# A change to a kernel

A Trainium2 kernel in raw Bass. Each change is traced through the code before it is run; then its result is given, and at the end why.

## The inputs

The reference program's inputs, by name, type and shape:

~~~text
x: float32 [2, 128, 256]
ctx_1024: float32 [2, 2048, 128]
mask_BxS2_bf1: bool [2, 2048]
L0_xattn_Wq: float32 [256, 2048]
L0_xattn_Wk: float32 [128, 1024]
L0_xattn_Wv: float32 [128, 1024]
L0_xattn_Wo: float32 [2048, 256]
L0_attn_w_q: float32 [256, 2048]
L0_attn_w_kv: float32 [256, 1024]
L0_attn_w_dense: float32 [2048, 256]
L0_ffn_gate_w: float32 [256, 16]
L0_ffn_expert_bias: float32 [16]
L0_ffn_shared_gate_w: float32 [256, 128]
L0_ffn_shared_up_w: float32 [256, 128]
L0_ffn_shared_down_w: float32 [128, 256]
L0_ffn_experts_gate_up: float32 [16, 256, 256]
L0_ffn_experts_down: float32 [16, 128, 256]
~~~

## The kernel

This version passes the check below. Parts that the changes do not touch are left out, as marked.

~~~python
from contextlib import ExitStack
import concourse.bass as bass
from concourse import mybir
ALU = mybir.AluOpType
ACT = mybir.ActivationFunctionType
AX = mybir.AxisListType
F32 = mybir.dt.float32
F32R = mybir.dt.float32r
U8 = mybir.dt.uint8
BF16 = mybir.dt.bfloat16
P = 128
NEG = -1e38
FAR = 3e38
EPS = 1e-5
def after(eng, sem, value):
    if not isinstance(value, int) or value > 0:
        eng.wait_ge(sem, value)
def later(g):
    return not isinstance(g, int) or g > 0
def perceiver_layer(nc, x, ctx_tokens, key_mask, xq_w, xk_w, xv_w, xo_w, sq_w, skv_w, sd_w,
                    gate_w, expert_bias, sh_gate_w, sh_up_w, sh_down_w, ex_gu_w, ex_down_w, out):
    B, T, H = x.shape
    _, KEYS, VIS = ctx_tokens.shape
    assert B == 2 and T == P and VIS == P and H == 2 * P
    HB = H // P
    XH = xq_w.shape[1] // P
    G = xk_w.shape[1] // P
    J = XH // G
    NBLK = KEYS // P
    CH = 512
    NCH = KEYS // CH
    SCALE = float(P) ** -0.5
    SH = sq_w.shape[1] // P
    R = skv_w.shape[1] // (2 * P)
# ... lines 35 to 39 left out
    QD = 4
    LN = P // QD
    PAIR = 2 * CH
# ... lines 43 to 60 left out
    with ExitStack() as stack:
        def sb(name, shape, dt=F32):
            return stack.enter_context(nc.sbuf_tensor(name, shape, dt))
        def sem(name):
            return stack.enter_context(nc.semaphore(name))
        resid = sb("resid", [P, B, H])
        xn = sb("xn", [P, B, H])
        xnT_hi = sb("xnT_hi", [P, HB, B * T], F32R)
        xnT_lo = sb("xnT_lo", [P, HB, B * T], F32R)
        ones = sb("ones", [P, CH])
        ident = sb("ident", [P, P])
# ... lines 72 to 76 left out
        ctxT_hi = sb("ctxT_hi", [P, B, KEYS], F32R)
        ctxT_lo = sb("ctxT_lo", [P, B, KEYS], F32R)
        mask_bias = sb("mask_bias", [P, B, KEYS], BF16)
        probs = sb("probs", [P, J, KEYS])
        blocks0 = sb("blocks0", [P, QD * J * NBLK * LN])
        with nc.sbuf_tensor("first_pT", [P, J, NBLK, P], F32) as first:
# ... lines 83 to 85 left out
        wq = sb("wq", [P, HB, J * P])
        wq_hi = sb("wq_hi", [P, HB, J * P], F32R)
        wq_lo = sb("wq_lo", [P, HB, J * P], F32R)
        wk = sb("wk", [P, P])
# ... lines 90 to 93 left out
        wkT_hi, wkT_lo = sb("wkT_hi", [P, P], F32R), sb("wkT_lo", [P, P], F32R)
        qT_hi, qT_lo = sb("qT_hi", [P, B * J * T], F32R), sb("qT_lo", [P, B * J * T], F32R)
        qk_hi = sb("qk_hi", [P, B, J, T], F32R)
        qk_lo = sb("qk_lo", [P, B, J, T], F32R)
# ... lines 98 to 103 left out
        lowest = sb("lowest", [P, B, J, 2])
        den = sb("den", [P, B, J])
        rden = sb("rden", [P, B, J])
        some_key = sb("some_key", [P, B, 1])
        gatew = sb("gatew", [P, HB, E])
        bias_b = sb("bias_b", [P, 1, E])
        rank = sb("rank", [P, 1, E])
        route = sb("route", [P, 7, B, E])
# ... lines 112 to 117 stand in the diff
        wq2_b = ctx_raw[:, 3072:4096]
        wkv2 = blocks0[:, 1024:1536]
        wd2 = blocks0[:, 1536:2560]
        parts_hi = ctxT_hi[:].rearrange("p b k -> p (b k)")
        parts_lo = ctxT_lo[:].rearrange("p b k -> p (b k)")
# ... lines 123 to 126 left out
        wk2_hi, wk2_lo = (v[:, 1024:1280].rearrange("p (k e) -> p k e", k=HB) for v in (parts_hi, parts_lo))
        wk2 = wkv2.rearrange("p (k s e) -> p k s e", k=HB, s=2)[:, :, 0, :]
# ... lines 129 to 154 left out
        pair = [stack.enter_context(nc.psum_tensor(f"pair{i}", [P, PAIR], F32)) for i in range(2)]
        rest_banks = [stack.enter_context(nc.psum_tensor(f"bank{i}", [P, CH], F32)) for i in range(4, 8)]
        bank = [pair[i // 2][:, i % 2 * CH:(i % 2 + 1) * CH] for i in range(4)] + [v[:] for v in rest_banks]
        X_BANK = bank[0:2]
        O_BANK = [bank[4][:, p * J * T:(p + 1) * J * T] for p in range(B)]
        O_FINAL = bank[3][:, 0:J * T]
        YO_BANK, WQK_BANK, Q_BANK = bank[5], bank[6], bank[7]
# ... lines 162 to 164 left out
        TURN_BANK = [bank[i] for i in (7, 6, 0, 1, 7, 6, 0, 1)]
# ... lines 166 to 178 left out
        ld_ctx = [sem(f"ld_ctx{i}") for i in range(B * NCH)]
        ld_mask = [sem(f"ld_mask{b}") for b in range(B)]
        ld_wq, ld_wk, ld_wv, ld_wo = sem("ld_wq"), sem("ld_wk"), sem("ld_wv"), sem("ld_wo")
        consts = sem("consts")
        mask_ready = sem("mask_ready")
        ln_stat, ln_pow, xn_ready = sem("ln_stat"), sem("ln_pow"), sem("xn_ready")
        xnT_psum, xnT_hi_ready, xnT_ready = sem("xnT_psum"), sem("xnT_hi_ready"), sem("xnT_ready")
        xnT_whole = sem("xnT_whole")
        wq_hi_ready, wq_ready = sem("wq_hi_ready"), sem("wq_ready")
        ctxT_psum, ctxT_hi_ready, ctxT_lo_ready = sem("ctxT_psum"), sem("ctxT_hi_ready"), sem("ctxT_lo_ready")
# ... lines 189 to 191 left out
        wkT_psum, wkT_hi_ready, wkT_ready = sem("wkT_psum"), sem("wkT_hi_ready"), sem("wkT_ready")
        q_psum, q_hi_ready, q_ready = sem("q_psum"), sem("q_hi_ready"), sem("q_ready")
        qk_psum, qk_hi_ready, qk_lo_ready = sem("qk_psum"), sem("qk_hi_ready"), sem("qk_lo_ready")
        scores, masked, exps, turned = sem("scores"), sem("masked"), sem("exps"), sem("turned")
        landed = [sem(f"landed{b}") for b in range(B)]
        pT_hi_ready, pT_lo_ready = sem("pT_hi_ready"), sem("pT_lo_ready")
        final_psum, final_hi_ready, final_lo_ready = sem("final_psum"), sem("final_hi_ready"), sem("final_lo_ready")
# ... lines 199 to 204 stand in the diff
        ld_wq2, ld_wkv2, ld_wd2 = [sem(f"ld_wq2_{i}") for i in range(2)], sem("ld_wkv2"), sem("ld_wd2")
        ld_wd2_last, wd2_last_hi_ready = sem("ld_wd2_last"), sem("wd2_last_hi_ready")
        wq2_hi_ready, wk2_hi_ready, wd2_hi_ready = sem("wq2_hi_ready"), sem("wk2_hi_ready"), sem("wd2_hi_ready")
# ... lines 208 to 230 left out
                          blocks[p][LN * a:LN * (a + 1), q]).then_inc(landed[p], 16)
        block = stack.enter_context(nc.Block())
        @block.sync
# ... lines 234 to 243 stand in the diff
                sp.dma_start(wv[:], xv_v[g]).then_inc(ld_wv, 16)
                sp.dma_start(wo[:], xo_v[g]).then_inc(ld_wo, 16)
            def load_mask(p):
                b = 1 - p
                sp.dma_start(mask8[:, p, :], key_mask[b:b + 1, :].broadcast_to([P, KEYS])).then_inc(ld_mask[p], 16)
            def load_ctx(c):
                p, k = divmod(c, NCH)
                sp.dma_start(ctx_raw[:, c * CH:(c + 1) * CH],
                             ctx_v[1 - p, :, k * CH:(k + 1) * CH]).then_inc(ld_ctx[c], 16)
# ... lines 253 to 263 left out
            sp.dma_start(gatew[:], gate_w.rearrange("(k p) e -> p k e", p=P)).then_inc(ld_gate, 16)
            sp.dma_start(bias_b[:, 0, :], expert_bias.rearrange("(a e) -> a e", a=1).broadcast_to([P, E])
                         ).then_inc(ld_gate, 16)
            def move_blocks(g, p):
                after(sp, av, 4 * (2 * g + p - 1))
                sp.wait_ge(turned, 2 * (2 * g + p) + 2)
# ... lines 270 to 290 left out
            def load_q(r):
                after(sp, wq2_ready, r - 1)
                sp.dma_start(wq2_of[r % 2][0].rearrange("p (k e) -> p k e", k=HB), sq_v[r]).then_inc(ld_wq2[r % 2], 16)
# ... lines 294 to 299 left out
            def load_d(r):
                if isinstance(r, int) and r == R - 1:
                    sp.wait_ge(wq2_ready, R - 1)
                    dst, done = wq2, ld_wd2_last
                else:
                    after(sp, wd2_ready, r)
                    dst, done = wd2, ld_wd2
                sp.dma_start(dst.rearrange("p (h n) -> p h n", h=HR), sd_v[r]).then_inc(done, 16)
            sp.wait_ge(landed[1], 256 * (G - 1))
# ... lines 309 to 311 left out
            sp.wait_ge(landed[0], 256 * (G - 1))
            load_q(1)
            sp.dma_start(ring_gu[:, 0, :, 0:F], sh_gate_w.rearrange("(k p) f -> p k f", p=P)).then_inc(ld_gu[0], 16)
            sp.dma_start(ring_gu[:, 0, :, F:2 * F], sh_up_w.rearrange("(k p) f -> p k f", p=P)).then_inc(ld_gu[0], 16)
            sp.dma_start(ring_dn[:, 0, :], sh_down_w).then_inc(ld_dn[0], 16)
            for m in range(1, RING):
                sp.dma_start(ring_gu[:, m], exgu_v[m - 1]).then_inc(ld_gu[m], 16)
                sp.dma_start(ring_dn[:, m, :], ex_down_w[m - 1]).then_inc(ld_dn[m], 16)
# ... lines 320 to 325 left out
            def load_expert(i, s):
                m = RING * i + s
                sp.wait_ge(gu_ready, m - RING + 1)
                sp.dma_start(ring_gu[:, s], exgu_v[m - 1]).then_inc(ld_gu[s], 16)
                sp.wait_ge(dn_ready, m - RING + 1)
                sp.dma_start(ring_dn[:, s, :], ex_down_w[m - 1]).then_inc(ld_dn[s], 16)
# ... lines 332 to 335 left out
            for b in range(B):
                sp.wait_ge(added3, B * E + b + 1)
                sp.dma_start(out_v[:, b, :], resid[:, b, :]).then_inc(stored, 16)
            sp.wait_ge(stored, 16 * B)
        @block.gpsimd
        def _(pool):
            pool.memset(ident[:], 0.0).then_inc(consts, 1)
# ... lines 343 to 347 left out
            pool.affine_select(out=ident[:], in_=ident[:], compare_op=ALU.not_equal, fill=1.0, base=0,
                               pattern=[[-1, P]], channel_multiplier=1).then_inc(consts, 1)
            pool.affine_select(out=causal[:], in_=causal[:], compare_op=ALU.is_ge, fill=NEG, base=0,
                               pattern=[[-1, P]], channel_multiplier=1).then_inc(consts, 1)
# ... lines 352 to 363 stand in the diff
                    (wv_hi, wv_lo), (wo_hi, wo_lo))
                pool.wait_ge(wv_hi_ready, g + 1)
                rest(v[1][:], wv[:], v[0][:], wv_ready)
# ... lines 367 to 372 left out
            def beats(g, wq_on):
                for c in range(4):
                    rest_p(2 * (g - 1), 0, c)
                if wq_on:
                    rest_wq(g + 2)
# ... lines 378 to 380 left out
            def ctx_rest(b):
                pool.wait_ge(ctx_hi_ready, NCH * (b + 1))
                rest(ctx_lo[:, b].rearrange("p i d -> p (i d)"), ctx_raw[:, b * KEYS:(b + 1) * KEYS],
                     ctx_hi[:, b].rearrange("p i d -> p (i d)"), ctx_lo_ready)
            def mask(b):
                pool.wait_ge(ld_mask[b], 16)
                for k in range(NCH):
# ... lines 388 to 397 stand in the diff
            ctx_rest(0)
            rest_wq(2)
            ctx_rest(1)
            rest_o(0)
            rest_wq(3)
# ... lines 403 to 433 left out
            pool.wait_ge(xn_ready, B + 1)
# ... lines 435 to 457 left out
            def split_down(first):
                pool.wait_ge(dn_hi_ready, RING)
                two = slice(first, first + 2)
                pool.tensor_tensor(dn_lo[:, two], ring_dn[:, two], dn_hi[:, two].bitcast(F32),
                                   ALU.subtract).then_inc(dn_ready, 2)
# ... lines 463 to 472 left out
        def _(pe):
            def product(dst, w, x, start, stop):
                pe.matmul(dst, w[1], x[0], start=start, stop=False)
                pe.matmul(dst, w[0], x[1], start=False, stop=False)
                return pe.matmul(dst, w[0], x[0], start=False, stop=stop)
            def ctx_chunk(c):
                p, k = divmod(c, NCH)
                pe.wait_ge(ld_ctx[c], 16)
                if c >= 4:
                    pe.wait_ge(ctxT_lo_ready, c - 1)
                for i in range(4):
                    blk = p * NBLK + 4 * k + i
# ... lines 485 to 501 stand in the diff
                                   (wq_hi[:, k, cols], wq_lo[:, k, cols]),
                                   [v[:, k, :].rearrange("p (b t) -> p b t", b=B) for v in (xnT_hi, xnT_lo)],
                                   k == 0, k == HB - 1)
# ... lines 505 to 512 stand in the diff
                if m % 4 == 0:
                    pe.wait_ge(qk_hi_ready, 2 * g + p + 1)
                    pe.wait_ge(qk_lo_ready, 2 * g + p + 1)
                after(pe, masked, BEATS * g + m - 1)
                for i in range(2):
                    keys = slice((2 * h + i) * CH, (2 * h + i + 1) * CH)
                    dst = bank[2 * (m % 2) + i]
                    last = product(dst, (qk_hi[:, p, j], qk_lo[:, p, j]), (ctxT_hi[:, p, keys], ctxT_lo[:, p, keys]),
                                   True, True)
                last.then_inc(scores, 1)
            def attend(u, p, c):
                pe.wait_ge(pT_lo_ready, 4 * (u - 1) + c + 1)
                dst = O_BANK[p].rearrange("p (j q t) -> p j q t", j=J, q=QD)
                for i in range(4):
                    blk = 4 * c + i
                    last = product(dst, (ctx_hi[:, p, blk], ctx_lo[:, p, blk]),
                                   (hi_block(c, i), lo_block(p, blk)), blk == 0, blk == NBLK - 1)
                last.then_inc(av, 1)
# ... lines 531 to 537 left out
            def out_project(n, g):
                w = (wq_hi, wq_lo) if isinstance(g, int) and g == G - 1 else (wo_hi, wo_lo)
                pe.wait_ge(wo_ready, g + 1)
                pe.wait_ge(yT_ready, n + 1)
                for j in range(J):
                    rows = slice(j * T, (j + 1) * T)
                    last = product(YO_BANK[:, j * H:(j + 1) * H], (yT_hi[:, rows], yT_lo[:, rows]),
                                   (w[0][:, j], w[1][:, j]), True, True)
                last.then_inc(out_psum, 1)
            def beat(g, m, fold_on, out_on, y_on):
# ... lines 548 to 568 left out
                if out_on and m == 3:
                    out_project(2 * (g - 2) + 1, g - 2)
                if y_on and m == 7:
                    out_project(2 * (g - 1), g - 1)
# ... lines 573 to 579 stand in the diff
                if f == 1:
                    pe.wait_ge(qk_lo_ready, 2)
                if f in (2, 3):
                    pe.wait_ge(ctxT_lo_ready, NCH + f + 1)
                if f >= 4:
                    pe.wait_ge(first_ready, (1, 2, 4, 3)[f - 4])
                for i in range(4):
# ... lines 587 to 619 stand in the diff
            pe.wait_ge(ctxT_lo_ready, NCH + 2)
            score(0, 4)
            turn_first(2)
            turn_first(3)
            pe.wait_ge(ctxT_lo_ready, 2 * NCH)
            score(0, 5)
            turn_first(4)
            turn_first(5)
            score(0, 6)
# ... lines 629 to 631 left out
            q_project(1, 0)
            q_project(1, 1)
# ... lines 634 to 657 stand in the diff
            attend(1, 1, 1)
            with pe.Fori(2, G - 1) as g:
                for m in range(BEATS):
                    beat(g, m, True, True, True)
            def turn_final(f):
# ... lines 663 to 668 left out
                for i in range(4):
                    cols = slice((4 * c + i) * P, (4 * c + i + 1) * P)
                    last = pe.transpose(TURN_BANK[f][:, i * P:(i + 1) * P], probs[:, j, cols], ident[:])
                last.then_inc(final_psum, 1)
            def attend_final(c):
                pe.wait_ge(final_lo_ready, 4 + c + 1)
                dst = O_FINAL.rearrange("p (j t) -> p j t", j=J)
                for i in range(4):
                    blk = 4 * c + i
                    last = product(dst, (ctx_hi[:, 1, blk], ctx_lo[:, 1, blk]),
                                   (ctxT_hi[:, :, blk * P:(blk + 1) * P], ctxT_lo[:, :, blk * P:(blk + 1) * P]),
                                   blk == 0, blk == NBLK - 1)
                last.then_inc(final_av, 1)
# ... lines 682 to 689 left out
            QA, QB, KV, D_BANK = bank[0], bank[1], bank[2], bank[7]
            SC, PC = bank[3:5], bank[5:7]
# ... lines 692 to 695 left out
            def query(r, head, cols, done):
                dst, h = (QA, QB)[head // 2], head % 2
                _, hi, lo = wq2_of[r % 2]
                for k in range(HB):
                    at = (k * HR + head) * P
                    last = product(dst[:, h * B * T + cols.start:h * B * T + cols.stop],
                                   (hi[:, at:at + P], lo[:, at:at + P]),
                                   [v[:, cols] for v in XT[k]], k == 0, k == HB - 1)
                if h == 1:
                    last.then_inc(done, 1)
            def queries2(r, cols):
                pe.wait_ge(wq2_ready, r + 1)
                for head in range(HR):
                    query(r, head, cols, (qa_psum, qb_psum)[head // 2])
            def keys_values2(r, cols, done):
                pe.wait_ge(wk2_ready, r + 1)
                pe.wait_ge(wv2_ready, r + 1)
                after(pe, v2_ready, r)
                for k in range(HB):
# ... lines 715 to 721 stand in the diff
                                         wv2[:, k], start=(k == 0), stop=(k == HB - 1))
                last.then_inc(done, 1)
# ... lines 724 to 734 left out
            def dense2(r):
                pe.wait_ge(wd2_ready, r + 1)
                for b in range(B):
                    pe.wait_ge(c2_ready, 2 * r + b + 1)
                    for h in range(HR):
                        cols = slice(h * P, (h + 1) * P)
# ... lines 741 to 744 left out
            def dense_end(r, b):
# ... lines 746 to 748 left out
                for h in range(HR):
                    cols = slice(h * P, (h + 1) * P)
# ... lines 751 to 755 left out
            def turn2(r, b):
                pe.wait_ge(s2_probs, 2 * r + b + 1)
                dst = TURN2_LAST[b] if isinstance(r, int) and r == R - 1 else PC[b]
# ... lines 759 to 809 left out
            pe.wait_ge(xnT_ready, B + 1)
# ... lines 811 to 821 left out
            pe.wait_ge(xnT_ready, 2 * B)
# ... lines 823 to 835 left out
            pe.wait_ge(xnT_ready, 3 * B)
            def gate_up(i, s):
# ... lines 838 to 840 left out
                for half in range(2):
                    for k in range(HB):
                        at = (2 * k + half) * F
                        mm = product(GU[s % 2][:, half * B * T:(half + 1) * B * T],
                                     (gu_hi[:, s, at:at + F], gu_lo[:, s, at:at + F]), XT[k], k == 0, k == HB - 1)
                mm.then_inc(gu_psum, 1)
            def down(i, s):
# ... lines 848 to 850 left out
                after(pe, added3, B * (m - (RING if isinstance(m, int) else 2) + 1))
                for b in range(B):
                    rows = slice(b * T, (b + 1) * T)
                    mm = product(DWN[s][:, b * H:(b + 1) * H], (hT_hi[:, s, rows], hT_lo[:, s, rows]),
                                 (dn_hi[:, s], dn_lo[:, s]), True, True)
# ... lines 856 to 862 stand in the diff
            mm.then_inc(logits, 1)
            gate_up(0, 0)
# ... lines 865 to 884 left out
        def _(act):
            act.preload_act_table(ACT.Exp)
            def ctx_chunk(c):
                b, k = divmod(c, NCH)
                act.wait_ge(ctxT_psum, c + 1)
                act.activation(ctxT_hi[:, b, k * CH:(k + 1) * CH], CTX_BANK[c][:], ACT.Copy).then_inc(ctxT_hi_ready, 1)
            def ctx_round(c):
                b, k = divmod(c, NCH)
                act.wait_ge(ld_ctx[c], 16)
                act.activation(ctx_hi[:, b, 4 * k:4 * k + 4].rearrange("p i d -> p (i d)"),
                               ctx_raw[:, c * CH:(c + 1) * CH], ACT.Copy).then_inc(ctx_hi_ready, 1)
            def xnT_copy(b, n, src):
                act.wait_ge(xnT_psum, B * n + b + 1)
                rows = src[:, 0:HB * P].rearrange("p (k t) -> p k t", k=HB)
                act.activation(xnT_hi[:, :, b * T:(b + 1) * T], rows, ACT.Copy).then_inc(xnT_hi_ready, 1)
                return rows
            def xnT_copy_whole(b, n, rows):
# ... lines 902 to 923 stand in the diff
                if isinstance(g, int) and g == G - 1:
                    act.wait_ge(qk_psum, G)
                    v, o = wkT_hi, wq_hi
                else:
                    after(act, out_psum, 2 * g)
                    v, o = wv_hi, wo_hi
                act.wait_ge(ld_wv, 16 * (g + 1))
                act.activation(v[:], wv[:], ACT.Copy).then_inc(wv_hi_ready, 1)
                act.wait_ge(ld_wo, 16 * (g + 1))
                act.activation(o[:], wo[:], ACT.Copy).then_inc(wo_hi_ready, 1)
            def exp_row(g, row):
                p, j = row // J, row % J
                act.wait_ge(masked, BEATS * g + 2 * row + 2)
                act.activation(probs[:, j], probs[:, j], ACT.Exp, bias=lowest[:, p, j, 1:2], scale=-1.0,
                               accum_out=den[:, p, j:j + 1]).then_inc(exps, 1)
            def p_round(g, p, c):
# ... lines 940 to 943 left out
                act.activation(hi_slot(c), chunk(p, c).bitcast(F32), ACT.Copy).then_inc(pT_hi_ready, 1)
            def oT_copy(n, src, p, done, count):
# ... lines 946 to 948 left out
                act.activation(oT_hi[:], src, ACT.Copy, scale=some_key[:, p]).then_inc(oT_hi_ready, 1)
            def yT_copy(n):
                act.wait_ge(y_psum, n + 1)
                act.activation(yT_hi[:], YO_BANK[:, 0:J * T], ACT.Copy).then_inc(yT_hi_ready, 1)
            def oT_unit(u, p):
                oT_copy(u, O_BANK[p], p, av, 4 * (u + 1))
            def group(g, wq_on, fold_on, out_on, last=False):
# ... lines 956 to 981 left out
                if not last:
                    exp_row(g, 3)
            def final_hi(f):
                act.wait_ge(final_psum, f + 1)
                act.activation(turned_block(f, 0), TURN_BANK[f], ACT.Copy).then_inc(final_hi_ready, 1)
            def copy_first(f):
                j, c = f // 4, f % 4
                if c == 3:
                    act.wait_ge(turned, j + 1)
                else:
# ... lines 992 to 1015 stand in the diff
            ctx_chunk(7)
            copy_first(1)
            exp_row(0, 1)
            for f in range(2, 6):
                copy_first(f)
            exp_row(0, 2)
            copy_first(6)
            copy_first(7)
# ... lines 1024 to 1045 stand in the diff
            p_round(0, 1, 3)
            exp_row(1, 3)
            with act.Fori(2, G - 2) as g:
                group(g, True, True, True)
            group(G - 2, False, True, True)
            group(G - 1, False, False, True, last=True)
# ... lines 1052 to 1054 left out
            exp_row(G - 1, 3)
# ... lines 1056 to 1065 left out
            act.activation(wq2_hi, wq2, ACT.Copy).then_inc(wq2_hi_ready, 1)
            act.wait_ge(ld_wkv2, 32)
            act.activation(wk2_hi, wk2, ACT.Copy).then_inc(wk2_hi_ready, 1)
            act.activation(wv2, wv2_raw, ACT.Copy).then_inc(wv2_ready, 1)
            yT_copy(LAST - 1)
            act.wait_ge(ld_wd2, 16)
            act.activation(wd2_hi, wd2, ACT.Copy).then_inc(wd2_hi_ready, 1)
            act.wait_ge(ld_wq2[1], 16)
            act.activation(wq2_b_hi, wq2_b, ACT.Copy).then_inc(wq2_hi_ready, 1)
            QA, KV, PC = bank[0], bank[2], bank[5:7]
            def q_half(cols):
                return QA[:].rearrange("p (h t) -> p h t", h=2)[:, :, cols]
            def copy_q(r):
                after(act, s2_psum, 2 * r)
                act.wait_ge(qa_psum, r + 1)
                act.activation(q2T[:, 0:2].rearrange("p h t -> p (h t)"), QA[:], ACT.Copy).then_inc(qa_ready, 1)
            def copy_k(r):
                act.wait_ge(kv2_psum, r + 1)
                act.activation(k2T, KV[:, 0:B * T], ACT.Copy).then_inc(k2_ready, 1)
# ... lines 1085 to 1089 left out
            def copy_c(r, b):
                after(act, c2_ready, 2 * (r - 1) + b + 1)
                act.wait_ge(c2_psum, 2 * r + b + 1)
                act.activation(c2_hi[:, b], PC[b][:], ACT.Copy).then_inc(c2_hi_ready, 1)
# ... lines 1094 to 1133 left out
            act.activation(q2T[:, 0:2, T:2 * T], q_half(slice(T, 2 * T)), ACT.Copy).then_inc(qa_ready, 1)
            exps2(0, 0)
            act.wait_ge(kv2_psum, 1)
            act.activation(k2T[:, T:2 * T], KV[:, T:2 * T], ACT.Copy).then_inc(k2_ready, 1)
# ... lines 1138 to 1151 left out
            def round_gu(m, s, fill):
                act.wait_ge(gu_psum, m - RING + 1)
                act.wait_ge(ld_gu[s], fill)
                act.activation(gu_hi[:, s], ring_gu[:, s].rearrange("p k f -> p (k f)"),
                               ACT.Copy).then_inc(gu_hi_ready, 1)
            def round_dn(m, s, fill):
                act.wait_ge(down_psum, m - RING + 1)
                act.wait_ge(ld_dn[s], fill)
                act.activation(dn_hi[:, s], ring_dn[:, s], ACT.Copy).then_inc(dn_hi_ready, 1)
            def unit(i, s, gu_on, dn_on):
# ... lines 1162 to 1167 left out
                act.activation(hT_hi[:, s], hT[:, s % 2], ACT.Copy).then_inc(h_hi_ready, 1)
# ... lines 1169 to 1176 left out
            for s in range(RING):
                unit(E // RING - 1, s, s < 2, s < RING - 1)
            silu(E, 0)
# ... lines 1180 to 1193 stand in the diff
            def xnT_rest(b, n, src):
                dve.wait_ge(xnT_hi_ready, B * n + b + 1)
                dve.tensor_tensor(xnT_lo[:, :, b * T:(b + 1) * T], src[:, 0:HB * P].rearrange("p (k t) -> p k t", k=HB),
                                  xnT_hi[:, :, b * T:(b + 1) * T].bitcast(F32), ALU.subtract).then_inc(xnT_ready, 1)
            def ctx_chunk(c):
                b, k = divmod(c, NCH)
                dve.wait_ge(ctxT_hi_ready, c + 1)
                cols = slice(k * CH, (k + 1) * CH)
                dve.tensor_tensor(ctxT_lo[:, b, cols], CTX_BANK[c][:], ctxT_hi[:, b, cols].bitcast(F32),
                                  ALU.subtract).then_inc(ctxT_lo_ready, 1)
            def fold_rest(g, p):
                b = 1 - p
                dve.wait_ge(qk_hi_ready, 2 * g + p + 1)
                dve.tensor_tensor(qk_lo[:, p].rearrange("p j t -> p (j t)"), WQK_BANK[:, b * J * T:(b + 1) * J * T],
                                  qk_hi[:, p].bitcast(F32).rearrange("p j t -> p (j t)"),
                                  ALU.subtract).then_inc(qk_lo_ready, 1)
            def rest_of(lo, src, hi, hi_ready, count, ready):
# ... lines 1211 to 1219 stand in the diff
                dve.reciprocal(rden[:, p], den[:, p]).then_inc(rden_step, 1)
            def any_key(p):
                dve.wait_ge(masked, 4 * p + 2)
                dve.tensor_scalar(some_key[:, p], lowest[:, p, 0, 1:2], NOKEY, None,
                                  ALU.is_lt).then_inc(some_key_ready, 1)
            def mask_pair(g, m):
                def count(v):
                    return v if isinstance(v, int) else dve.to_reg(v)
                M = BEATS * g + m
                p, j, h = m // 4, m // 2 % 2, m % 2
                scored, free = count(M + 1), count(M if h else 4 * g + m // 2 - 1)
                if not isinstance(g, int):
                    dve.wait_ge(mask_ready, B * NCH)
                if h:
                    dve.wait_ge(masked, free)
                else:
                    after(dve, turned, free)
                dve.wait_ge(scores, scored)
                keys = slice(h * PAIR, (h + 1) * PAIR)
                dve.tensor_tensor_reduce(out=probs[:, j, keys], in0=pair[m % 2][:], in1=mask_bias[:, p, keys],
                                         scale=-SCALE, scalar=lowest[:, p, j, 0:1] if h else FAR,
                                         op0=ALU.add, op1=ALU.min,
                                         accum_out=lowest[:, p, j, h:h + 1]).then_inc(masked, 1)
            def turn(g, row):
# ... lines 1244 to 1247 left out
                dve.transpose(blocks[p][:, :, j].rearrange("p q k t -> p k q t"),
                              probs[:, j].rearrange("p (k q t) -> p k q t", q=QD, t=LN)).then_inc(turned, 1)
            def oT_rest(n, src, p):
                dve.wait_ge(oT_hi_ready, n + 1)
                dve.scalar_tensor_tensor(oT_lo[:], src, some_key[:, p], oT_hi[:].bitcast(F32),
                                         ALU.mult, ALU.subtract).then_inc(oT_ready, 1)
            def yT_rest(n):
                rest_of(yT_lo, YO_BANK, yT_hi, yT_hi_ready, n, yT_ready)
# ... lines 1256 to 1296 left out
            def final_lo(f):
                dve.wait_ge(final_hi_ready, f + 1)
                dve.tensor_tensor(turned_block(f, 1), TURN_BANK[f], turned_block(f, 0).bitcast(F32),
                                  ALU.subtract).then_inc(final_lo_ready, 1)
            QB, KV, D_BANK = bank[1], bank[2], bank[7]
            SC, PC = bank[3:5], bank[5:7]
            def first_qb(b, done, count, ready):
                cols = slice(b * T, (b + 1) * T)
                dve.wait_ge(done, count)
                dve.tensor_copy(q2T[:, 2:4, cols],
                                QB[:].rearrange("p (h t) -> p h t", h=2)[:, :, cols]).then_inc(ready, 1)
# ... lines 1308 to 1323 left out
            def round_kv(r):
                after(dve, kv2_psum, r)
                dve.wait_ge(ld_wkv2, 32 * (r + 1))
                round_to(wk2_hi, wk2, wk2_hi_ready)
                dve.tensor_copy(wv2, wv2_raw).then_inc(wv2_ready, 1)
            def round_d(r):
                after(dve, d2_psum, r)
# ... lines 1331 to 1355 stand in the diff
            ctx_chunk(6)
            ctx_chunk(7)
            any_key(0)
            dve.wait_ge(mask_ready, NCH + 2)
            mask_pair(0, 4)
            dve.wait_ge(mask_ready, B * NCH)
            mask_pair(0, 5)
            any_key(1)
            mask_pair(0, 6)
# ... lines 1365 to 1380 stand in the diff
            dve.wait_ge(ctx_lo_ready, B)
# ... lines 1382 to 1391 stand in the diff
            mask_pair(1, 7)
            turn(1, 2)
# ... lines 1394 to 1396 left out
            group(G - 1, False, True, last=True)
# ... lines 1398 to 1433 left out
            def rest_c(r):
                for b in range(B):
                    dve.wait_ge(c2_hi_ready, 2 * r + b + 1)
                    dve.tensor_tensor(c2_lo[:, b], PC[b][:], c2_hi[:, b].bitcast(F32),
                                      ALU.subtract).then_inc(c2_ready, 1)
# ... lines 1439 to 1589 left out
~~~

## The check

Each version is built for the chip and then run in the instruction-level simulator with its race detector on. The run must end, and the outputs must be finite and agree with the reference within bounds. A version can fail by a data race, a semaphore race, a deadlock, NaN or inf, wrong values, a read of memory that it has not written, or a refusal by the build. The simulator fills memory that was never written with NaN and refuses most reads of bytes that still belong to an earlier tile. The race detector takes semaphore waits and drains, with what follows from them, as order. Queue order serves between TensorE's matmuls and transposes, except in the row-tile case below; on another engine it does not order a compute instruction's write after an earlier compute instruction's read, whatever the distance. It also counts as data races, when nothing orders them, two engines on one PSUM bank and 32-partition quadrant, reads included; two matmuls from different row tiles of one tiling mode into one bank and quadrant; and two Pool instructions in which different Q7 cores both read or both write the same 16 partitions, the cores being counted from each operand's start partition. A wait on an engine's compute instruction covers its earlier compute instructions. Most reads of SBUF or PSUM bytes last written under another tensor's name are refused, padding included.

## Change 1, to the kernel above

~~~diff
--- before.py
+++ after.py
@@ -112,6 +112,8 @@
         r1 = sb("r1", [P, 6, B, 1])
         sc = route[:, 0]
         xnT = ones[:].rearrange("p (k t) -> p k t", k=HB)
+        q0 = probs[:, 1, 0:B * J * T]
+        wkT0 = probs[:, 1, B * J * T:B * J * T + P]
         mask8 = blocks0[:, 0:B * KEYS // 4].bitcast(U8).rearrange("p (b k) -> p b k", b=B)
         blocks = [v.rearrange("p (q j k t) -> p q j k t", q=QD, j=J, k=NBLK) for v in (ctx_raw[:], blocks0[:])]
         wq2 = blocks0[:, 0:1024]
@@ -199,6 +201,9 @@
         av, final_av = sem("av"), sem("final_av")
         rden_step, some_key_ready = sem("rden_step"), sem("some_key_ready")
         first_psum, first_ready = sem("first_psum"), sem("first_ready")
+        q0_psum = [sem(f"q0_psum{b}") for b in range(B)]
+        q0_ready = [sem(f"q0_ready{b}") for b in range(B)]
+        wkT0_psum, wkT0_ready, qk0_psum = sem("wkT0_psum"), sem("wkT0_ready"), sem("qk0_psum")
         oT_hi_ready, oT_ready, y_psum, yT_hi_ready, yT_ready, out_psum, added = (
             sem("oT_hi_ready"), sem("oT_ready"), sem("y_psum"), sem("yT_hi_ready"), sem("yT_ready"),
             sem("out_psum"), sem("added"))
@@ -234,10 +239,16 @@
         def _(sp):
             sp.dma_start(resid[:], x_v).then_inc(ld_x, 16)
             def load_wq(g):
-                after(sp, wq_ready, g)
+                if isinstance(g, int) and g == 1:
+                    sp.wait_ge(q0_psum[0], 1)
+                elif not isinstance(g, int) or g:
+                    sp.wait_ge(wq_ready, g - 1)
                 sp.dma_start(wq[:], xq_v[g]).then_inc(ld_wq, 16)
             def load_wk(g):
-                after(sp, wkT_psum, g)
+                if isinstance(g, int) and g == 1:
+                    sp.wait_ge(wkT0_psum, 1)
+                elif not isinstance(g, int) or g:
+                    sp.wait_ge(wkT_psum, g - 1)
                 sp.dma_start(wk[:], xk_v[g]).then_inc(ld_wk, 16)
             def load_o(g):
                 after(sp, wo_ready, g)
@@ -352,12 +363,12 @@
             pool.memset(ones[:], 1.0).then_inc(consts, 1)
             pool.wait_ge(consts, 7)
             def power(b, n):
-                pool.wait_ge(ln_stat, 3 * (B * n + b + 1))
+                pool.wait_ge(ln_stat, 3 * (B * n + (b if n else 1 - b) + 1))
                 pool.tensor_tensor(rstd[:, b], var_eps[:, b], minus_half[:], ALU.pow).then_inc(ln_pow, 1)
             def rest(dst, src, hi, ready):
                 pool.tensor_tensor(dst, src, hi.bitcast(F32), ALU.subtract).then_inc(ready, 1)
             def rest_wq(g):
-                pool.wait_ge(wq_hi_ready, g + 1)
+                pool.wait_ge(wq_hi_ready, g)
                 rest(wq_lo[:], wq[:], wq_hi[:], wq_ready)
             def rest_o(g):
                 v, o = ((wkT_hi, wkT_lo), (wq_hi, wq_lo)) if isinstance(g, int) and g == G - 1 else (
@@ -388,10 +399,8 @@
                     pool.tensor_scalar(mask_bias[:, b, k * CH:(k + 1) * CH].rearrange("p (i q) -> p i q", q=P),
                                        mask8[:, b].rearrange("p (q i) -> p i q", i=NBLK)[:, 4 * k:4 * k + 4, :],
                                        -1.0, -NEG, ALU.add, ALU.mult).then_inc(mask_ready, 1)
+            power(1, 0)
             power(0, 0)
-            power(1, 0)
-            pool.wait_ge(xn_ready, B)
-            rest_wq(0)
             mask(0)
             rest_wq(1)
             mask(1)
@@ -485,17 +494,17 @@
                     last = pe.transpose(CTX_BANK[c][:, i * P:(i + 1) * P], ctx_raw[:, blk * P:(blk + 1) * P], ident[:])
                 last.then_inc(ctxT_psum, 1)
             def xn_transpose(b, n, dst):
-                pe.wait_ge(xn_ready, B * n + b + 1)
+                pe.wait_ge(xn_ready, B * n + (b if n else 1 - b) + 1)
                 for k in range(HB):
                     last = pe.transpose(dst[:, k * P:(k + 1) * P], xn[:, b, k * P:(k + 1) * P], ident[:])
                 last.then_inc(xnT_psum, 1)
             def wk_transpose(g):
                 pe.wait_ge(ld_wk, 16 * (g + 1))
                 after(pe, qk_lo_ready, 2 * g)
-                pe.transpose(WQK_BANK[:, 0:P], wk[:], ident[:]).then_inc(wkT_psum, 1)
+                pe.transpose(WQK_BANK[:, 0:P], wk[:], ident[:]).then_inc(wkT_psum if later(g) else wkT0_psum, 1)
             def q_project(g, j):
                 if j == 0:
-                    pe.wait_ge(wq_ready, g + 1)
+                    pe.wait_ge(wq_ready, g)
                 for k in range(HB):
                     cols = slice(j * P, (j + 1) * P)
                     last = product(Q_BANK.rearrange("p (b j t) -> p j b t", b=B, j=J)[:, j],
@@ -505,8 +514,8 @@
                 if j == J - 1:
                     last.then_inc(q_psum, 1)
             def q_fold(g):
-                pe.wait_ge(wkT_ready, g + 1)
-                pe.wait_ge(q_ready, g + 1)
+                pe.wait_ge(wkT_ready, g)
+                pe.wait_ge(q_ready, g)
                 product(WQK_BANK[:], (wkT_hi[:], wkT_lo[:]), (qT_hi[:], qT_lo[:]), True, True).then_inc(qk_psum, 1)
             def score(g, m):
                 p, j, h = m // 4, m // 2 % 2, m % 2
@@ -573,7 +582,25 @@
             pe.wait_ge(consts, 7)
             def busy(count):
                 for _ in range(count):
-                    pe.matmul(Q_BANK[:, 0:P], ones[:, 0:P], ones[:, 0:P], start=True, stop=True)
+                    pe.matmul(Q_BANK[:, 0:P], ident[:], ident[:], start=True, stop=True)
+            def q0_project(b):
+                pe.wait_ge(xnT_whole, 2 - b)
+                for j in range(J):
+                    for k in range(HB):
+                        last = pe.matmul(Q_BANK[:, (b * J + j) * T:(b * J + j + 1) * T], wq[:, k, j * P:(j + 1) * P],
+                                         xnT[:, k, b * T:(b + 1) * T], start=(k == 0), stop=(k == HB - 1))
+                last.then_inc(q0_psum[b], 1)
+            def q0_fold(b):
+                pe.wait_ge(wkT0_ready, 1)
+                pe.wait_ge(q0_ready[b], 1)
+                cols = slice(b * J * T, (b + 1) * J * T)
+                pe.matmul(WQK_BANK[:, cols], wkT0, q0[:, cols], start=True, stop=True
+                          ).then_inc(qk_psum if b == 0 else qk0_psum, 1)
+            def score_half(m, i):
+                dst = bank[2 * (m % 2) + i]
+                keys = slice((2 * m + i) * CH, (2 * m + i + 1) * CH)
+                return product(dst, (qk_hi[:, 0, 0], qk_lo[:, 0, 0]), (ctxT_hi[:, 0, keys], ctxT_lo[:, 0, keys]),
+                               True, True)
             def turn_first(f):
                 j, c = f // 4, f % 4
                 pe.wait_ge(exps, j + 1)
@@ -587,33 +614,44 @@
                     cols = slice((4 * c + i) * P, (4 * c + i + 1) * P)
                     last = pe.transpose(FIRST_BANK[f][:, i * P:(i + 1) * P], probs[:, j, cols], ident[:])
                 last.then_inc(turned if c == 3 else first_psum, 1)
-            def attend_first(c):
+            def attend_first(first, end):
                 pe.wait_ge(first_ready, 2 * J * 2)
                 dst = O_BANK[0].rearrange("p (j t) -> p j t", j=J)
-                for blk in range(4 * c, 4 * c + 4):
+                for blk in range(first, end):
                     last = pe.matmul(dst, ctx_raw[:, blk * P:(blk + 1) * P], first_pT[:, :, blk, :],
                                      start=(blk == 0), stop=(blk == NBLK - 1))
-                last.then_inc(av, 1)
+                    if blk % 4 == 3:
+                        last.then_inc(av, 1)
             pe.matmul(Q_BANK[:], ones[:, 0:P], ones[:], start=True, stop=True)
             busy(3)
+            xn_transpose(1, 0, X_BANK[1])
+            busy(1)
             xn_transpose(0, 0, X_BANK[0])
-            busy(1)
-            xn_transpose(1, 0, X_BANK[1])
             wk_transpose(0)
+            pe.wait_ge(ld_wq, 16)
+            q0_project(1)
             ctx_chunk(0)
-            pe.wait_ge(xnT_ready, B)
-            q_project(0, 0)
-            q_project(0, 1)
+            q0_fold(1)
             ctx_chunk(1)
-            q_fold(0)
+            q0_project(0)
+            pe.wait_ge(qk_hi_ready, 1)
+            pe.wait_ge(qk_lo_ready, 1)
+            pe.wait_ge(ctxT_lo_ready, 1)
+            score_half(0, 0)
             ctx_chunk(2)
             ctx_chunk(3)
-            for m in range(4):
-                if m < 2:
-                    pe.wait_ge(ctxT_lo_ready, 2 * m + 2)
-                score(0, m)
-                if m < 3:
-                    ctx_chunk(NCH + m)
+            pe.wait_ge(ctxT_lo_ready, 2)
+            score_half(0, 1).then_inc(scores, 1)
+            q0_fold(0)
+            pe.wait_ge(ctxT_lo_ready, 3)
+            score_half(1, 0)
+            pe.wait_ge(ctxT_lo_ready, NCH)
+            score_half(1, 1).then_inc(scores, 1)
+            ctx_chunk(NCH)
+            score(0, 2)
+            ctx_chunk(NCH + 1)
+            score(0, 3)
+            ctx_chunk(NCH + 2)
             turn_first(0)
             turn_first(1)
             ctx_chunk(2 * NCH - 1)
@@ -634,24 +672,24 @@
             pe.wait_ge(first_ready, 6)
             wk_transpose(1)
             score(0, 7)
-            attend_first(0)
             q_fold(1)
-            attend_first(1)
+            attend_first(0, 4)
             score(1, 0)
             score(1, 1)
-            attend_first(2)
+            attend_first(4, 10)
             score(1, 2)
+            attend_first(10, 12)
+            score(1, 3)
+            attend_first(12, 16)
             q_project(2, 0)
             q_project(2, 1)
             wk_transpose(2)
-            score(1, 3)
-            attend_first(3)
             score(1, 4)
-            score(1, 5)
             y_project(0, 0)
             q_fold(2)
+            score(1, 5)
+            out_project(0, 0)
             score(1, 6)
-            out_project(0, 0)
             score(1, 7)
             pe.wait_ge(ctx_lo_ready, B)
             attend(1, 1, 0)
@@ -715,7 +753,7 @@
                     product(KV[:, cols], (wk2_hi[:, k], wk2_lo[:, k]), [v[:, cols] for v in XT[k]],
                             k == 0, k == HB - 1)
                 if isinstance(r, int) and r == 0:
-                    pe.wait_ge(xnT_whole, cols.stop // T)
+                    pe.wait_ge(xnT_whole, B + cols.stop // T)
                 for b in range(cols.start // T, cols.stop // T):
                     for k in range(HB):
                         last = pe.matmul(KV[:, (B + b) * P:(B + b + 1) * P], xnT[:, k, b * T:(b + 1) * T],
@@ -856,7 +894,7 @@
                 mm.then_inc(down_psum, 1)
             pe.wait_ge(ld_gate, 32)
             for b in range(B):
-                pe.wait_ge(xnT_whole, B + b + 1)
+                pe.wait_ge(xnT_whole, 2 * B + b + 1)
                 for k in range(HB):
                     mm = pe.matmul(bank[6][:, b * E:(b + 1) * E], xnT[:, k, b * T:(b + 1) * T], gatew[:, k, :],
                                    start=(k == 0), stop=(k == HB - 1))
@@ -902,22 +940,24 @@
                 act.wait_ge(xnT_ready, B * n + b + 1)
                 act.activation(xnT[:, :, b * T:(b + 1) * T], rows, ACT.Copy).then_inc(xnT_whole, 1)
             def wkT_copy(g):
-                act.wait_ge(wkT_psum, g + 1)
+                act.wait_ge(wkT_psum, g)
                 act.activation(wkT_hi[:], WQK_BANK[:, 0:P], ACT.Copy).then_inc(wkT_hi_ready, 1)
             def q_copy(g):
-                act.wait_ge(q_psum, g + 1)
+                act.wait_ge(q_psum, g)
                 act.activation(qT_hi[:], Q_BANK[:], ACT.Copy).then_inc(q_hi_ready, 1)
             def fold_copy(g, p):
-                if p == 0:
+                if p == 0 and not later(g):
+                    act.wait_ge(qk0_psum, 1)
+                elif p == 0 or not later(g):
                     act.wait_ge(qk_psum, g + 1)
-                else:
+                if p == 1:
                     act.wait_ge(qk_lo_ready, 2 * g + 1)
                 b = 1 - p
                 after(act, scores, BEATS * (g - 1) + 4 * (p + 1))
                 act.activation(qk_hi[:, p].rearrange("p j t -> p (j t)"), WQK_BANK[:, b * J * T:(b + 1) * J * T],
                                ACT.Copy).then_inc(qk_hi_ready, 1)
             def wq_round(g):
-                after(act, q_psum, g)
+                after(act, q_psum, g - 1)
                 act.wait_ge(ld_wq, 16 * (g + 1))
                 act.activation(wq_hi[:], wq[:], ACT.Copy).then_inc(wq_hi_ready, 1)
             def o_round(g):
@@ -992,24 +1032,35 @@
                     act.wait_ge(first_psum, 3 * j + c + 1)
                 act.activation(first_pT[:, j, 4 * c:4 * c + 4].rearrange("p k t -> p (k t)"),
                                FIRST_BANK[f], ACT.Copy).then_inc(first_ready, 1)
-            wq_round(0)
-            for b in range(B):
-                xnT_copy(b, 0, X_BANK[b])
-            wkT_copy(0)
+            for b in (1, 0):
+                act.wait_ge(xnT_psum, 2 - b)
+                act.activation(xnT[:, :, b * T:(b + 1) * T],
+                               X_BANK[b][:, 0:HB * P].rearrange("p (k t) -> p k t", k=HB),
+                               ACT.Copy).then_inc(xnT_whole, 1)
+            act.wait_ge(wkT0_psum, 1)
+            act.activation(wkT0, WQK_BANK[:, 0:P], ACT.Copy).then_inc(wkT0_ready, 1)
+            def q0_copy(b):
+                act.wait_ge(q0_psum[b], 1)
+                cols = slice(b * J * T, (b + 1) * J * T)
+                act.activation(q0[:, cols], Q_BANK[:, cols], ACT.Copy).then_inc(q0_ready[b], 1)
+            q0_copy(1)
             ctx_chunk(0)
-            ctx_round(0)
-            q_copy(0)
+            fold_copy(0, 0)
             ctx_chunk(1)
-            fold_copy(0, 0)
+            q0_copy(0)
+            act.wait_ge(xnT_whole, B)
+            act.activation(xnT_hi[:].rearrange("p k t -> p (k t)"), xnT[:].rearrange("p k t -> p (k t)"),
+                           ACT.Copy).then_inc(xnT_hi_ready, B)
             ctx_chunk(2)
             ctx_chunk(3)
+            ctx_round(0)
             fold_copy(0, 1)
             ctx_round(1)
+            ctx_chunk(4)
             ctx_round(2)
-            ctx_chunk(4)
             ctx_round(3)
+            ctx_chunk(5)
             wq_round(1)
-            ctx_chunk(5)
             exp_row(0, 0)
             ctx_chunk(6)
             copy_first(0)
@@ -1024,22 +1075,23 @@
             q_copy(1)
             wkT_copy(1)
             wq_round(2)
-            for c in range(NCH, 2 * NCH - 1):
-                ctx_round(c)
+            ctx_round(NCH)
+            ctx_round(NCH + 1)
+            fold_copy(1, 0)
             exp_row(0, 3)
-            fold_copy(1, 0)
             fold_copy(1, 1)
-            ctx_round(2 * NCH - 1)
+            ctx_round(NCH + 2)
+            ctx_round(NCH + 3)
             o_round(0)
             exp_row(1, 0)
+            exp_row(1, 1)
+            oT_unit(0, 0)
             q_copy(2)
             wkT_copy(2)
-            exp_row(1, 1)
-            oT_unit(0, 0)
             wq_round(3)
             p_round(0, 1, 0)
+            yT_copy(0)
             fold_copy(2, 0)
-            yT_copy(0)
             p_round(0, 1, 1)
             exp_row(1, 2)
             p_round(0, 1, 2)
@@ -1180,14 +1232,14 @@
         @block.vector
         def _(dve):
             def norm_stats(b, n):
-                o = 3 * (B * n + b)
+                o = 3 * (B * n + (b if n else 1 - b))
                 dve.bn_stats(stats[:, b, :], resid[:, b, :]).then_inc(ln_stat, 1)
                 dve.wait_ge(ln_stat, o + 1)
                 dve.bn_aggr(meanvar[:, b, :], stats[:, b, :]).then_inc(ln_stat, 1)
                 dve.wait_ge(ln_stat, o + 2)
                 dve.tensor_scalar(var_eps[:, b], meanvar[:, b, 1:2], EPS, None, ALU.add).then_inc(ln_stat, 1)
             def norm_apply(b, n):
-                dve.wait_ge(ln_pow, B * n + b + 1)
+                dve.wait_ge(ln_pow, B * n + (b if n else 1 - b) + 1)
                 after(dve, xnT_psum, B * (n - 1) + b + 1)
                 dve.tensor_scalar(xn[:, b, :], resid[:, b, :], meanvar[:, b, 0:1], rstd[:, b],
                                   ALU.subtract, ALU.mult).then_inc(xn_ready, 1)
@@ -1211,9 +1263,9 @@
                 dve.wait_ge(hi_ready, count + 1)
                 dve.tensor_tensor(lo[:], src[:, 0:lo.shape[1]], hi[:].bitcast(F32), ALU.subtract).then_inc(ready, 1)
             def wkT_rest(g):
-                rest_of(wkT_lo, WQK_BANK, wkT_hi, wkT_hi_ready, g, wkT_ready)
+                rest_of(wkT_lo, WQK_BANK, wkT_hi, wkT_hi_ready, g - 1, wkT_ready)
             def q_rest(g):
-                rest_of(qT_lo, Q_BANK, qT_hi, q_hi_ready, g, q_ready)
+                rest_of(qT_lo, Q_BANK, qT_hi, q_hi_ready, g - 1, q_ready)
             def denominators(u, p):
                 dve.wait_ge(exps, 2 * u + 2)
                 after(dve, added, 2 * (u - 1))
@@ -1331,25 +1383,25 @@
                 dve.wait_ge(ld_wd2, 16 * (r + 1))
                 round_to(wd2_hi, wd2, wd2_hi_ready)
             dve.wait_ge(ld_x, 16)
+            norm_stats(1, 0)
             norm_stats(0, 0)
-            norm_stats(1, 0)
+            norm_apply(1, 0)
             norm_apply(0, 0)
-            norm_apply(1, 0)
-            for b in range(B):
-                xnT_rest(b, 0, X_BANK[b])
-            wkT_rest(0)
             ctx_chunk(0)
-            q_rest(0)
+            fold_rest(0, 0)
             ctx_chunk(1)
-            fold_rest(0, 0)
             ctx_chunk(2)
             ctx_chunk(3)
+            dve.wait_ge(xnT_hi_ready, B)
+            dve.tensor_tensor(xnT_lo[:].rearrange("p k t -> p (k t)"), xnT[:].rearrange("p k t -> p (k t)"),
+                              xnT_hi[:].bitcast(F32).rearrange("p k t -> p (k t)"),
+                              ALU.subtract).then_inc(xnT_ready, B)
             dve.wait_ge(mask_ready, 2)
             mask_pair(0, 0)
+            fold_rest(0, 1)
             ctx_chunk(4)
             dve.wait_ge(mask_ready, NCH)
             mask_pair(0, 1)
-            fold_rest(0, 1)
             mask_pair(0, 2)
             ctx_chunk(5)
             mask_pair(0, 3)
@@ -1365,16 +1417,14 @@
             q_rest(1)
             wkT_rest(1)
             mask_pair(0, 7)
+            fold_rest(1, 0)
             turn(0, 2)
-            fold_rest(1, 0)
             turn(0, 3)
             mask_pair(1, 0)
             fold_rest(1, 1)
+            mask_pair(1, 1)
             denominators(0, 0)
-            mask_pair(1, 1)
             mask_pair(1, 2)
-            q_rest(2)
-            wkT_rest(2)
             mask_pair(1, 3)
             dve.wait_ge(ctxT_psum, B * NCH)
             dve.wait_ge(ctx_hi_ready, B * NCH)
@@ -1382,10 +1432,12 @@
             dve.wait_ge(av, 4)
             turn(1, 0)
             oT_rest(0, O_BANK[0], 0)
+            q_rest(2)
+            wkT_rest(2)
             turn(1, 1)
             mask_pair(1, 4)
+            yT_rest(0)
             fold_rest(2, 0)
-            yT_rest(0)
             denominators(1, 1)
             mask_pair(1, 5)
             mask_pair(1, 6)
~~~

### Trace

1. Hunks in order.
- Views `q0 = probs[:, 1, 0:512]` and `wkT0 = probs[:, 1, 512:640]`.
- New semaphores `q0_psum`, `q0_ready`, `wkT0_psum`, `wkT0_ready`, `qk0_psum`.
- `load_wq` and `load_wk` wait one count lower, and g == 1 waits on the new semaphores.
- Pool: `power` counts for batch 1 first, `rest_wq` waits one lower, `rest_wq(0)` goes.
- PE helpers: `xn_transpose`, `wk_transpose`, `q_project` and `q_fold` have new counts.
- PE start: `busy` reads `ident`; `q0_project`, `q0_fold`, `score_half` and a split `attend_first` (banks 0-3, 4, 6, 7) are new.
- PE middle: `q_project(2)`, `q_fold(2)`, scores and `out_project(0, 0)` are reordered.
- `xnT_whole` waits rise by 2 in two places.
- ACT: copy counts fall by one, `fold_copy` gets `qk0_psum`, the prologue is rewritten, and `fold_copy(1, 0)`, `q_copy(2)`, `yT_copy(0)` move.
- DVE: norm order, rest counts, the prologue, then `fold_rest(1, 0)`, `mask_pair(1, 1)`, `q_rest(2)` and `yT_rest(0)` move.

2. Do the norm counts agree with the swapped batches? `norm_stats(1, 0)` has o = 0 and raises `ln_stat` to 3. `power(1, 0)` waits 3*(0+0+1) = 3. `norm_apply(1, 0)` waits `ln_pow` 1, and `xn_transpose(1, 0)` waits `xn_ready` 1. Batch 0 uses 6, 2 and 2. For n = 1 the formulas are the old ones. They agree.

3. `xnT` is a view of `ones`. ACT writes it after `xnT_psum` 1. The matmul that reads `ones` comes before that transpose on PE, and a wait covers earlier instructions. `busy` now reads `ident`, ready at `consts` 7. `q0_project(1)` waits `xnT_whole` 1 and `q0_project(0)` waits 2, matching the ACT loop `(1, 0)`. Uses of `ones` in left-out lines cannot be judged.

4. Is bank 7 shared unsafely? `q0_project(0)` writes columns 0:256 while ACT might read 256:512 in `q0_copy(1)`. PE reaches it after `q0_fold(1)`, which has waited `q0_ready[1]`. Later writes to bank 7 follow `q0_fold(0)`, which waits `q0_ready[0]`. Each start clears only bits of finished groups, so the data remain. Both waits protect the bank.

5. Bank 6: `q0_fold(1)` writes 256:512 and raises `qk0_psum`; `fold_copy(0, 0)` waits for it and reads b = 1, the same columns. `q0_fold(0)` writes the bank only after PE has waited `qk_hi_ready` 1 and `qk_lo_ready` 1, so both readers have finished. `fold_copy(0, 1)` takes the `elif` and waits `qk_psum` 1. `wk_transpose(1)` waits `qk_lo_ready` 2.

6. When is the scratch in `probs[:, 1]` overwritten? First by `mask_pair(0, 2)`, which waits `scores` 3. That comes from `score(0, 2)`, behind `q0_fold(0)` on PE, which has itself waited for the ACT writes. `mask_pair(0, 0)` and `(0, 1)` write j = 0. The scratch is dead by then.

7. `score_half(0, 0)` needs chunk 0 (`ctxT_lo_ready` 1), `(0, 1)` needs 2, `(1, 0)` needs 3, `(1, 1)` needs 4. Banks 0 and 1 were emptied under `xnT_whole` 2. `CTX_BANK` itself is left out, so its overlap with bank 0 for chunk 1 is not shown. `scores` gets one increment per pair, so `mask_pair` counts stay right.

8. Weight counts: `wq_round(1)` is the first `wq_hi_ready`, `rest_wq(1)` waits 1, and `q_project(1)` waits `wq_ready` 1. `load_wq(1)` waits `q0_psum[0]`, behind both raw readers of `wq`. `load_wq(2)` waits `wq_ready` 1. `wkT_psum`, `wkT_ready`, `q_psum` and `q_ready` are all one lower with their waits. `qk_psum` keeps one increment per group, with `q0_fold(0)` as the first. The SP order in left-out lines is not judged.

9. `xnT_whole` receives two early increments, so B + 1, B + 2 and 2B + b + 1 are right. The later ACT overwrite of `xnT` waits `xnT_ready` 3, behind the DVE read.

10. Could the reordered middle hang? `q_fold(1)` needs `q_rest(1)` and `wkT_rest(1)`, before `mask_pair(0, 7)` on DVE. `fold_copy(1, 0)` needs `qk_psum` 2 and `scores` 4. `score(1, 0)` needs `qk_lo_ready` 3, now reached before `turn(0, 2)`. `score(1, 3)` needs `masked` 10, then `exp_row(1, 1)` needs 12 from `mask_pair(1, 3)`. `q_fold(2)` needs `q_rest(2)`, after `oT_rest(0)`, whose `av` 4 comes from `attend_first(12, 16)`. `out_project(0, 0)` needs `yT_rest(0)`, which precedes `mask_pair(1, 5)`. No cycle appears. `av` gets increments at blocks 3, 7, 11 and 15, four in all.

11. The move of `mask_pair(1, 1)` ahead of `denominators(0, 0)` touches `den`. The latter waits `exps` 2 and runs `dve.reciprocal(rden[:, p], den[:, p])` with p = 0, reading `den[:, 0, 0:2]`. Who rewrites those bytes? `exp_row(1, 0)`: row 0 gives p = 0, j = 0, `accum_out=den[:, 0, 0:1]`. It waits `masked` BEATS*1 + 0 + 2 = 10.

12. Which instruction makes `masked` 10? Group 0 gives 8, `mask_pair(1, 0)` 9, `mask_pair(1, 1)` 10. Before the change the reciprocal stood before `mask_pair(1, 1)` on DVE, so the wait covered that read. Now the reciprocal is issued after it, and `masked` 10 says nothing of it.

13. Does some other ACT wait close the gap? Before `exp_row(1, 0)` ACT runs `fold_copy(1, 1)` (`qk_lo_ready` 3, from `fold_rest(1, 0)`, and `scores` 8), `ctx_round(NCH + 2)`, `ctx_round(NCH + 3)` and `o_round(0)` (`ld_wv`, `ld_wo`). None follows the reciprocal, and `exp_row` has no wait on `rden_step`. In the other direction, the reciprocal waits only `exps` 2, plus `added` when u > 1, so it is not ordered after `exp_row(1, 0)` (`exps` 5) either. The pair is unordered both ways.

14. Compare unit (1, 1): `denominators(1, 1)` stands before `mask_pair(1, 5)`, and `exp_row(1, 2)`, which rewrites `den[:, 1, 0]`, waits `masked` 14 from that very call. That read is covered; only the first one lost its cover.

15. Weighing: the forecast is a data race between the DVE read of `den[:, 0, 0]` in `denominators(0, 0)` and the ACT accumulator write of `exp_row(1, 0)`. The missing order holds on every schedule, so the detector should report it even if the reciprocal runs in time. Wrong values in group 0 would be only a possible later effect. The bank and load-order doubts rest on unseen lines and rank below.

Verdict before the run: it fails with a data race (chance of passing: 4 in 100).

### Result

The version failed with a data race.

~~~text
RaceCondition: Single-core race (core 0)
WRITE(den) without proper synchronization with prior op READ(den) which is DVE instruction #48, but this WRITE is only synchronized with DVE instructions through #47.
Prior Instruction I-3174 : DVE Reciprocal wait:S[exps]>=2 out=[dt.float32@rden_set:[[4, 128], [1, 2]]] in=[dt.float32@den_set:[[4, 128], [1, 2]]]  update:S[rden_step]++1
Current Instruction I-2490 : ACT Activation wait:S[masked]>=10 out=[dt.float32@probs_set:[[4096, 128], [1, 2048]], dt.float32@den_set:[[4, 128], [1, 1]]] in=[dt.float32@probs_set:[[4096, 128], [1, 2048]], dt.float32@lowest_set+1:[[8, 128], [1, 1]], -1, 0] func=ActivationFunctionType.Exp  update:S[exps]++1
~~~

## Trying a fix

Steps 11 to 13 found this fault: DVE instruction #48 is the Reciprocal of `denominators(0, 0)`, #47 is `mask_pair(1, 1)`, and the Exp waiting `masked` 10 is `exp_row(1, 0)`. The repair puts the read back before the call whose increment makes 10.

~~~diff
--- before.py
+++ after.py
@@ -1423,6 +1423,6 @@
             mask_pair(1, 0)
             fold_rest(1, 1)
+            denominators(0, 0)
             mask_pair(1, 1)
-            denominators(0, 0)
             mask_pair(1, 2)
             mask_pair(1, 3)
~~~

With the reciprocal ahead of `mask_pair(1, 1)`, `masked` 10 covers its read of `den`, and `exp_row(1, 1)` at 12 is covered too. Its wait, `exps` 2, needs only `exp_row(0, 1)`, so no cycle is added and no count changes. The remaining risk is a second fault that this race hid, in the reordered middle or in left-out lines, which outweighs any risk of the swap. Chance of passing: 84 in 100.

The patched version passed the check.

The run confirms that the swap removes the reported race and that no second fault shows under the check; the patched version was not run on a chip. The patch cures the fault and adds no wait. It gives up one reordering of the change, `mask_pair(1, 1)` ahead of the reciprocal. A ScalarE wait for `rden_step` 1 before `exp_row(1, 0)` would also supply the order and keep that reordering, but it was not tried.

## Why change 1 failed

The deciding rule comes from the check: a wait on an engine's compute instruction covers its earlier compute instructions, not later ones. Before the change the reciprocal preceded the increment that the accumulator write waits for, so its read was protected by its place in VectorE's order, with no wait of its own.

On a chip the order is equally absent, and the Trainium skill's overview calls unsynchronised access by two engines a real hazard. The reciprocal is short and its `exps` wait is already met, whereas the accumulator sums over 2048 elements, so it would likely win. Harm is unclear and not run.

The trace in hindsight. The forecast was right. Steps 11 to 13 decided it, and they hold: the two accesses to `den[:, 0, 0]`, the recount of `masked`, and the search of ScalarE's other waits. Step 14's contrast also recounts: `exp_row(1, 2)` waits 8 + 4 + 2 = 14, met by `mask_pair(1, 5)`, which follows `denominators(1, 1)`.

Steps 3, 7 and 8 left doubts about uses of `ones`, the overlap of `CTX_BANK` and the order of SP loads. Those rested on left-out lines. The patched version keeps the same prologue and passed, so under the simulator's check they are settled as harmless. Step 15 named wrong values only as possible; no run shows them.

To carry over. When an instruction is moved to after others on its engine, find every wait that is met by an increment of an instruction it now follows. Check whether that wait was also ordering the moved instruction's reads or writes before a later conflicting access, and whether anything else still orders them.
